# A change to a kernel

A Trainium2 kernel in raw Bass. Each change is traced through the code before it is run; then its result is given, and at the end why.

## The inputs

From the reference program:

~~~python
kernel_name = 'mk_adj_resnorm_d4_adj_256_89f9fb'
~~~

The reference program's inputs, by name, type and shape:

~~~text
x: float32 [16, 1024, 256]
adj: float32 [16, 1024, 1024]
L0_gnn_W_q: float32 [256, 256]
L0_gnn_W_k: float32 [256, 256]
L0_gnn_W_v: float32 [256, 256]
L0_gnn_W_e: float32 [8, 1]
L0_gnn_W_o: float32 [256, 256]
L1_gnn_gamma: float32 [256]
L1_gnn_beta: float32 [256]
L1_gnn_W_self: float32 [256, 256]
L1_gnn_W_neigh: float32 [256, 256]
L2_gnn_W_rel: float32 [256, 256]
L2_gnn_b_rel: float32 [256]
L2_gnn_W_root: float32 [256, 256]
L2_gnn_ln_gamma: float32 [256]
L2_gnn_ln_beta: float32 [256]
L3_gnn_eps: float32 [1]
L3_gnn_W1: float32 [256, 512]
L3_gnn_b1: float32 [512]
L3_gnn_W2: float32 [512, 256]
L3_gnn_b2: float32 [256]
~~~

## The kernel

This version passes the check below. Parts that the changes do not touch are left out, as marked.

~~~python
from contextlib import ExitStack
import concourse.bass as bass
from concourse import mybir
F32 = mybir.dt.float32
F32R = mybir.dt.float32r
BF16 = mybir.dt.bfloat16
I32 = mybir.dt.int32
ALU = mybir.AluOpType
ACT = mybir.ActivationFunctionType
AX = mybir.AxisListType
P = 128
LN_EPS = 1e-5
MASKED = -1e30
WE_FLOOR = 1e-12
KB = 1024
class Tally:
    def __init__(self, sem, per_batch, base=0):
        self.sem, self.per_batch, self.base = sem, per_batch, base
    def at(self, b, count):
        return b * self.per_batch + (self.base + count)
def gnn_stack_kernel(nc: bass.Bass, x, adj, W_qT, W_kT, W_vT, W_e, W_oT, L1_gamma, L1_beta, L1_W_self, L1_W_neigh,
                     L2_W_rel, L2_b_rel, L2_W_root, L2_gamma, L2_beta, L3_eps, L3_W1, L3_b1, L3_W2, L3_b2, out):
    B, N, D = x.shape
    H = W_e.shape[0]
    HD = D // H
    HID = L3_W1.shape[1]
    NT = N // P
    CT = D // P
    KT = HID // P
    HALF = 512
    NH = N // HALF
    TPH = HALF // P
    NP = NT // 2
    G = P // HD
    HG = H // G
    UNITS = NT * H
    GROUPS = UNITS // G
    ROW_SLOTS = 7
    DMA_HEADS = (2, 6)
    POOL_HEADS = H - len(DMA_HEADS)
    PT_SLOTS = 6
    AV_STEPS = ((0, 4), (4, 8))
    EARLY_ADJ = 3
    LAG = 2
    AV_LAG = LAG + G + 1
    OUT_LAG = AV_LAG + len(AV_STEPS)
    TURNS = UNITS + LAG + EARLY_ADJ
    SCALE = float(HD) ** -0.5
    TERMS = 3
    STACK = TERMS * G * 16
# ... lines 51 to 55 left out
    with ctx:
        place = [(nc.sbuf_base + 63) // 64 * 64]
        def at(name, offset, shape, dt):
            return nc.alloc_sbuf_tensor_at(name, shape, dt, offset=offset).ap()
        def sb(name, shape, dt=F32):
            size = 2 if dt == BF16 else 4
            for n in shape[1:]:
                size *= n
            offset = place[0]
            place[0] += (size + 63) // 64 * 64
            return at(name, offset, shape, dt)
        wq = sb("wq", [P, CT, D])
        wk = sb("wk", [P, CT, D])
        wv = sb("wv", [P, CT, D])
        wo = sb("wo", [P, CT, D])
        w_ns = sb("w_ns", [P, CT, 2, D])
        w_rel = sb("w_rel", [P, CT, D])
        w_root = sb("w_root", [P, CT, D])
        w1_hi = sb("w1_hi", [P, CT, HID], F32R)
        w1_lo = sb("w1_lo", [P, CT, HID], F32R)
        w2 = sb("w2", [P, KT, D])
        brel_bc = sb("brel_bc", [P, D])
        b2_bc = sb("b2_bc", [P, D])
        we_bc = sb("we_bc", [P, H])
        we_neg = sb("we_neg", [P, H])
        q_scale = sb("q_scale", [P, CT])
        side = sb("side", [P, H], I32)
        one_eps = sb("one_eps", [P, 1])
        gam = [sb(f"gam{i}", [P, CT]) for i in range(2)]
        bet = [sb(f"bet{i}", [P, CT]) for i in range(2)]
        b1 = sb("b1", [P, KT])
# ... lines 87 to 131 left out
        oT = at("oT", m + 60 * KB, [P, CT, N], F32)
        res = at("res", m, [P, NT, D], F32)
        cur = at("cur", m + 8 * KB, [P, NT, D], F32)
        xn = at("xn", m + 16 * KB, [P, NT, D], F32)
        xT = at("xT", m + 16 * KB, [P, CT, N], F32)
        nT = at("nT", m + 24 * KB, [P, CT, N], F32)
        hT_hi = at("hT_hi", m + 24 * KB, [P, CT, N], F32R)
        hT_lo = at("hT_lo", m, [P, CT, N], F32R)
        w1_raw = at("w1_raw", m, [P, CT, HID], F32)
        we_ge, we_sign, we_abs, we_floor, we_safe, we_inv, we_below = [at(f"we_step{i}", m + 8 * KB + 64 * i, [P, H], F32)
                                                                       for i in range(7)]
        eps_bc = at("eps_bc", m + 9 * KB, [P, 1], F32)
        y_out = [at("y_out0", m + 64 * KB, [P, TPH, D], F32), at("y_out1", m + 60 * KB, [P, TPH, D], F32)]
        z_hi = at("z_hi", m + 32 * KB, [P, NT, D], F32R)
        z_lo = at("z_lo", m + 40 * KB, [P, NT, D], F32R)
        pre = at("pre", m + 48 * KB, [P, NT, D], F32)
        soft = at("soft", m + 56 * KB, [P, NT, D], F32)
        x2d = at("x2d", m + 56 * KB, [P, NT, D], F32)
        uT = at("uT", m + 48 * KB, [P, KT, N], F32)
        def late_bank(k):
            return bank[(6, 4, 5, 7)[k % 4]]
        psum = ctx.enter_context(nc.psum_tensor("psum", [P, 8, HALF], F32))
        bank = [psum[:, i, :] for i in range(8)]
        def score_bank(n, half):
            return bank[2 * (n % 2) + half]
        def pT_bank(k):
            return bank[4 + k % 3]
        out_ps = bank[7][:, 0:P]
        rinv_ps = bank[7][:, P:2 * P]
        def score_pair(n):
            return psum[:, 2 * (n % 2):2 * (n % 2) + 2, :].rearrange("p a j -> p (a j)")
        def sem(name):
            return ctx.enter_context(nc.semaphore(name))
        def tally(name, per_batch, base=0):
            return Tally(sem(name), per_batch, base)
        MOVERS = "ADADADAD"
        def pool_rows(n):
            return n // H * POOL_HEADS + sum(h not in DMA_HEADS for h in range(n % H))
        def moves(who, k):
            return k // len(MOVERS) * MOVERS.count(who) + MOVERS[:k % len(MOVERS)].count(who)
        def moved_by(who, k):
            return MOVERS[k % len(MOVERS)] == who
        WEIGHT_DMAS = 15
        CONSTS = 4
        we_in = sem("we_in")
        we_steps = sem("we_steps")
        q_scaled = sem("q_scaled")
        projections_in = sem("projections_in")
        weights_in = sem("weights_in")
        consts = sem("consts")
        pool_passed = sem("pool_passed")
        dve_passed = sem("dve_passed")
        sp_passed = sem("sp_passed")
        w1_hi_done = sem("w1_hi_done")
        w1_lo_done = sem("w1_lo_done")
        ident_zero = sem("ident_zero")
        ident_done = sem("ident_done")
        x_in = tally("x_in", 32)
        adj_in = [tally(f"adj_in{i}", 16) for i in range(NP)]
        q_stacked = [tally(f"q_stacked{i}", 2 * STACK) for i in range(2)]
        k_stacked = tally("k_stacked", NH * STACK)
        out_stored = tally("out_stored", 32, base=32)
        xT_ps = tally("xT_ps", 4)
        xT_act = tally("xT_act", 2)
# ... lines 196 to 245 left out
        conv_b = tally("conv_b", NP)
        x2d_done = tally("x2d_done", NT)
        shift_steps = [tally(f"shift_steps{i}", 2 * NH) for i in range(2)]
        doubled = tally("doubled", 2 * NH)
        b2_added = tally("b2_added", NT)
        h_ps = tally("h_ps", 4)
        h_hi = tally("h_hi", 4)
        h_lo = tally("h_lo", 4)
        u_ps = tally("u_ps", KT * NH)
        u_act = tally("u_act", KT * NH // 2)
        u_dve = tally("u_dve", KT * NH // 2)
        y3_ps = tally("y3_ps", NP)
        y_done = tally("y_done", NT)
        def rows(t, pair):
            return t[:, 2 * pair:2 * pair + 2, :]
        def half_rows(t, half):
            return t[:, half * TPH:(half + 1) * TPH, :]
        def bank_pair(i):
            return bank[i][:, :].rearrange("p (t d) -> p t d", t=2)
        def over_pair(v):
            return v[:, :].unsqueeze(1).to_broadcast([P, 2, D])
        block = ctx.enter_context(nc.Block())
        @block.sync
        def _(sp):
            def load_projections():
                for dst, src in ((wq, W_qT), (wk, W_kT), (wv, W_vT)):
                    sp.dma_start(dst, src.rearrange("(t p) n -> p t n", p=P)).then_inc(projections_in, 16)
            def load_weights():
                n = 0
                for dst, src in ((wo, W_oT), (w_rel, L2_W_rel), (w_root, L2_W_root), (w1_raw, L3_W1), (w2, L3_W2)):
                    sp.dma_start(dst, src.rearrange("(t p) n -> p t n", p=P)).then_inc(weights_in, 16)
                    n += 1
                for i, src in enumerate((L1_W_neigh, L1_W_self)):
                    sp.dma_start(w_ns[:, :, i, :], src.rearrange("(t p) n -> p t n", p=P)).then_inc(weights_in, 16)
                    n += 1
                for dst, src in ((brel_bc, L2_b_rel), (b2_bc, L3_b2)):
                    sp.dma_start(dst, src.partition_broadcast(P)).then_inc(weights_in, 16)
                    n += 1
                sp.dma_start(eps_bc, L3_eps.partition_broadcast(P)).then_inc(weights_in, 16)
                n += 1
                with nc.allow_non_contiguous_dma("per-partition vectors of a few hundred values"):
                    for dst, src in ((gam[0], L1_gamma), (bet[0], L1_beta), (gam[1], L2_gamma), (bet[1], L2_beta),
                                     (b1, L3_b1)):
                        sp.dma_start(dst, src.rearrange("(t p) -> p t", p=P)).then_inc(weights_in, 16)
                        n += 1
                assert n == WEIGHT_DMAS
            def load_x(b):
                sp.dma_start(x0, x_t[b]).then_inc(x_in.sem, 16)
            def load_adj(b, v, i):
                sp.dma_start(rows(adj_n[v], i), adj_t[b][:, 2 * i:2 * i + 2, :]).then_inc(adj_in[i].sem, 16)
            def stack_k(b, v, half):
                for r in range(G):
                    for part, src in enumerate((k_hi[v], k_lo[v], k_hi[v])):
                        sp.dma_start(ks[HD * part:HD * (part + 1), half, r::G, :].bitcast(F32),
                                     src[HD * r:HD * (r + 1), :, half * HALF:(half + 1) * HALF].bitcast(F32))\
                            .then_inc(k_stacked.sem, 16)
            def stack_q(b, v, pair, quarters=range(G)):
                cols = slice(2 * P * pair, 2 * P * (pair + 1))
                for r in quarters:
                    for part, src in enumerate((q_hi[v], q_hi[v], q_lo[v])):
                        sp.dma_start(qs[v][HD * part:HD * (part + 1), pair % 2, r::G, :].bitcast(F32),
                                     src[HD * r:HD * (r + 1), :, cols].bitcast(F32))\
                            .then_inc(q_stacked[pair % 2].sem, 16)
            def store(b, half):
                sp.wait_ge(y_done.sem, y_done.at(b, TPH * (half + 1)))
                sp.dma_start(out_t[b][:, half * TPH:(half + 1) * TPH, :], y_out[half]).then_inc(out_stored.sem, 16)
            def batch(b, v, has_next):
                for t in range(NT):
                    sp.wait_ge(sided.sem, sided.at(b, 3 * t + 3))
                    sp.sem_inc(sp_passed)
                    for i, h in enumerate(DMA_HEADS):
                        n = H * t + h
                        if n >= ROW_SLOTS:
                            sp.wait_ge(pT_ps.sem, pT_ps.at(b, 2 * (n - ROW_SLOTS) + 2))
                        sp.sem_inc(sp_passed)
                        sp.dma_start(row[:, n % ROW_SLOTS, :], adj_sided[t % 2][:, bass.ds(shift[i], N)])\
                            .then_inc(row_in[i].sem, 16)
                        if t in (2, 4):
                            pair = t // 2 + 1
                            sp.wait_ge(scores.sem, scores.at(b, 2 * H * (pair - 1)))
                            stack_q(b, v, pair, (2 * i, 2 * i + 1))
                sp.wait_ge(bias_done.sem, bias_done.at(b, POOL_HEADS * (NT - 1)))
                sp.sem_inc(sp_passed)
                sp.wait_ge(row_in[1].sem, row_in[1].at(b, 16 * (NT - 1)))
                sp.sem_inc(sp_passed)
                load_x(b)
                if has_next:
                    sp.wait_ge(summed[0].sem, summed[0].at(b, NP))
                    load_x(b + 1)
                    sp.wait_ge(h_ps.sem, h_ps.at(b, CT))
                    sp.wait_ge(qk_hi.sem, qk_hi.at(b + 1, 8))
                    sp.wait_ge(qk_lo.sem, qk_lo.at(b + 1, 8))
                    stack_k(b + 1, 1 - v, 0)
                    for i in range(NP // 2):
                        load_adj(b + 1, 1 - v, i)
                    sp.wait_ge(h_ps.sem, h_ps.at(b, CT * NH))
                    stack_k(b + 1, 1 - v, 1)
                    sp.wait_ge(k_stacked.sem, k_stacked.at(b + 1, NH * STACK))
                    stack_q(b + 1, 1 - v, 0)
                    for i in range(NP // 2, NP):
                        load_adj(b + 1, 1 - v, i)
                    stack_q(b + 1, 1 - v, 1)
                for half in range(NH):
                    store(b, half)
# ... lines 350 to 397 left out
            def norm_shift(b, l, half):
                ts = slice(half * TPH, (half + 1) * TPH)
                pool.wait_ge(rstd_done[l].sem, rstd_done[l].at(b, half + 1))
                nc.gpsimd.tensor_tensor(mean_root[:, :, ts], mv[:, ts, 0:1].rearrange("p t o -> p o t")
                                        .to_broadcast([P, 2, TPH]), rstd[:, :, ts], ALU.mult)\
                    .then_inc(shift_steps[l].sem, 1)
                pool.wait_ge(shift_steps[l].sem, shift_steps[l].at(b, 2 * half + 1))
                pool.sem_inc(pool_passed)
                nc.gpsimd.tensor_scalar(neg_mean[:, :, ts], mean_root[:, :, ts], -1.0, 0.0, ALU.mult, ALU.add)\
                    .then_inc(shift_steps[l].sem, 1)
# ... lines 408 to 410 left out
            def no_edge(b, v, t):
                if t % 2 == 0:
                    pool.wait_ge(adj_in[t // 2].sem, adj_in[t // 2].at(b, 16))
                if t == 0:
                    pool.wait_ge(xT_ps.sem, xT_ps.at(b, 4))
                elif t >= 2:
                    pool.wait_ge(bias_done.sem, bias_done.at(b, POOL_HEADS * (t - 1)))
                    pool.wait_ge(row_in[1].sem, row_in[1].at(b, 16 * (t - 1)))
                pool.sem_inc(pool_passed)
                nc.gpsimd.tensor_scalar(adj_sided[t % 2][:, N:2 * N], adj_n[v][:, t, :], 0.0, -MASKED, ALU.is_equal,
                                        ALU.mult).then_inc(sided.sem, 1)
            def below(b, v, t):
                pool.wait_ge(sided.sem, sided.at(b, 3 * t + 1))
                nc.gpsimd.tensor_tensor(adj_sided[t % 2][:, 0:N], adj_n[v][:, t, :], adj_sided[t % 2][:, N:2 * N],
                                        ALU.subtract).then_inc(sided.sem, 1)
            def above(b, v, t):
                pool.wait_ge(sided.sem, sided.at(b, 3 * t + 2))
                nc.gpsimd.tensor_tensor(adj_sided[t % 2][:, N:2 * N], adj_n[v][:, t, :], adj_sided[t % 2][:, N:2 * N],
                                        ALU.add).then_inc(sided.sem, 1)
            def batch(b, v, has_next):
                for n in range(UNITS):
                    t, h = n // H, n % H
                    if h == 0:
                        pool.wait_ge(sided.sem, sided.at(b, 3 * t + 3))
                    if h not in DMA_HEADS:
                        if n >= ROW_SLOTS:
                            pool.wait_ge(pT_ps.sem, pT_ps.at(b, 2 * (n - ROW_SLOTS) + 2))
                        pool.sem_inc(pool_passed)
                        nc.gpsimd.tensor_copy(row[:, n % ROW_SLOTS, :], adj_sided[t % 2][:, bass.ds(shift[h], N)])\
                            .then_inc(bias_done.sem, 1)
                    if h % 2 == 1 and h < H - 1 and t + 1 < NT:
                        (no_edge, below, above)[h // 2](b, v, t + 1)
                for half in range(NH):
                    norm_root(b, 0, half)
                    norm_shift(b, 0, half)
                pool.wait_ge(shift_steps[0].sem, shift_steps[0].at(b, 2 * NH))
                pool.sem_inc(pool_passed)
                for t in range(NT):
                    nc.gpsimd.tensor_scalar(cur[:, t, :], res[:, t, :], rstd[:, 0, t:t + 1], neg_mean[:, 0, t:t + 1],
                                            ALU.mult, ALU.add).then_inc(x1_done.sem, 1)
                pool.wait_ge(dout_done.sem, dout_done.at(b, 1))
                pool.sem_inc(pool_passed)
                nc.gpsimd.tensor_scalar(deg0, deg, 0.0, 1.0, ALU.is_equal, ALU.mult).then_inc(deg_steps.sem, 1)
                pool.wait_ge(deg_steps.sem, deg_steps.at(b, 1))
                nc.gpsimd.tensor_tensor(deg1, deg, deg0, ALU.add).then_inc(deg_steps.sem, 1)
                pool.wait_ge(deg_steps.sem, deg_steps.at(b, 2))
                nc.gpsimd.tensor_tensor(degp, deg1, nhalf, ALU.pow).then_inc(deg_steps.sem, 1)
                pool.wait_ge(deg_steps.sem, deg_steps.at(b, 3))
                nc.gpsimd.tensor_tensor(s_deg, degp, deg0, ALU.subtract).then_inc(deg_steps.sem, 1)
                pool.wait_ge(deg_steps.sem, deg_steps.at(b, 4))
                pool.sem_inc(pool_passed)
                nc.gpsimd.tensor_scalar(ns_out, s_deg[:, 1, :], -1.0, 0.0, ALU.mult, ALU.add).then_inc(deg_steps.sem, 1)
                for half in range(NH):
                    norm_root(b, 1, half)
                for half in range(NH):
                    norm_shift(b, 1, half)
                    ts = slice(half * TPH, (half + 1) * TPH)
                    pool.wait_ge(shift_steps[1].sem, shift_steps[1].at(b, 2 * (half + 1)))
                    pool.sem_inc(pool_passed)
                    nc.gpsimd.tensor_scalar(root2[:, ts], rstd[:, 0, ts], 2.0, 0.0, ALU.mult, ALU.add)\
                        .then_inc(doubled.sem, 1)
                    nc.gpsimd.tensor_scalar(neg_mean2[:, ts], neg_mean[:, 0, ts], 2.0, 0.0, ALU.mult, ALU.add)\
                        .then_inc(doubled.sem, 1)
                    pool.wait_ge(doubled.sem, doubled.at(b, 2 * (half + 1)))
                    pool.sem_inc(pool_passed)
                    for t in range(half * TPH, (half + 1) * TPH):
                        nc.gpsimd.tensor_scalar(x2d[:, t, :], res[:, t, :], root2[:, t:t + 1], neg_mean2[:, t:t + 1],
                                                ALU.mult, ALU.add).then_inc(x2d_done.sem, 1)
                for half in range(NH):
                    norm_root(b, 2, half)
                pool.wait_ge(h_ps.sem, h_ps.at(b, 4))
                for t in range(NT):
                    nc.gpsimd.tensor_tensor(cur[:, t, :], cur[:, t, :], b2_bc, ALU.add).then_inc(b2_added.sem, 1)
                if has_next:
                    for step in (no_edge, below, above):
                        step(b + 1, 1 - v, 0)
                for half in range(NH):
                    norm_root(b, 3, half)
# ... lines 489 to 496 left out
        def _(act):
            nc.scalar.preload_act_table_set("natural_log_exp_and_others")
            act.wait_ge(q_scaled, G)
            def transpose_x(b):
                for k in (0, 2):
                    act.wait_ge(xT_ps.sem, xT_ps.at(b, k + 1))
                    nc.scalar.activation(xT[:, k % CT, (k // CT) * HALF:(k // CT + 1) * HALF], bank[k], ACT.Copy)\
                        .then_inc(xT_act.sem, 1)
            def project(b, first, hi):
                for k in range(4):
                    act.wait_ge(qk_ps.sem, qk_ps.at(b, first + k + 1))
                    scaled = q_scale[:, k // 2:k // 2 + 1] if first == 0 else 1.0
                    nc.scalar.activation(hi[:, k // 2, (k % 2) * HALF:(k % 2 + 1) * HALF], bank[first + k], ACT.Copy,
                                         scale=scaled).then_inc(qk_hi.sem, 1)
            def project_v(b):
                for k in (0, 2):
                    act.wait_ge(v_ps.sem, v_ps.at(b, k + 1))
                    nc.scalar.activation(rows(v_sb, k), bank_pair(4 + k), ACT.Copy).then_inc(v_act.sem, 1)
            def batch(b, v, has_next):
                def adjT_high(k):
                    act.wait_ge(adjT_ps.sem, adjT_ps.at(b, k + 1))
                    half, j = k // NT, k % NT
                    nc.scalar.activation(adjT_hi[v][:, half, j, :], late_bank(k),
                                         ACT.Identity, accum_out=d_part[:, 1, j, half:half + 1])\
                        .then_inc(adjT_hi_done.sem, 1)
# ... lines 522 to 553 left out
                def normalise(half):
                    act.wait_ge(shift_steps[0].sem, shift_steps[0].at(b, 2 * (half + 1)))
                    for t in range(half * TPH, (half + 1) * TPH):
                        nc.scalar.activation(xn[:, t, :], res[:, t, :], ACT.Identity, scale=rstd[:, 1, t:t + 1],
                                             bias=neg_mean[:, 1, t:t + 1]).then_inc(xn_done[0].sem, 1)
                for k in range(EARLY_ADJ, NT * NH):
                    adjT_high(k)
# ... lines 561 to 563 left out
                def norm_transposed(l, half, first):
                    k = CT * half
                    act.wait_ge(nT_ps[l].sem, nT_ps[l].at(b, k + 1))
                    nc.scalar.activation(nT[:, 0, half * HALF:(half + 1) * HALF], bank[first + k], ACT.Identity,
                                         scale=gam[l][:, 0:1], bias=bet[l][:, 0:1]).then_inc(nT_act[l].sem, 1)
                for half in range(NH):
                    norm_transposed(0, half, 0)
                for t in range(NT):
                    act.wait_ge(zs_ps.sem, zs_ps.at(b, t + 1))
                    nc.scalar.activation(pre[:, t, :], late_bank(t)[:, D:2 * D], ACT.Copy).then_inc(self_sb.sem, 1)
                    if t == 0:
                        act.wait_ge(deg_steps.sem, deg_steps.at(b, 4))
                    nc.scalar.activation(z_hi[:, t, :], late_bank(t)[:, 0:D], ACT.Copy, scale=s_deg[:, 0, t:t + 1])\
                        .then_inc(z_hi_done[0].sem, 1)
                for t in range(NT):
# ... lines 579 to 582 left out
                    act.wait_ge(exp_done.sem, exp_done.at(b, t + 1))
                    nc.scalar.activation(soft[:, t, :], soft[:, t, :], ACT.Ln, bias=1.0).then_inc(ln_done.sem, 1)
                    if t == NT - 2:
                        norm_transposed(1, 0, 4)
                for half in range(NH):
                    if half == 1:
                        norm_transposed(1, 1, 4)
                    for i in range(half * NP // NH, (half + 1) * NP // NH):
                        act.wait_ge(z2_ps.sem, z2_ps.at(b, i + 1))
                        nc.scalar.activation(rows(z_hi, i), bank_pair(i), ACT.Copy).then_inc(z_hi_done[1].sem, 1)
                if has_next:
                    transpose_x(b + 1)
                    project(b + 1, 0, q_hi[1 - v])
                act.wait_ge(conv_ps.sem, conv_ps.at(b, NP))
                for i in range(NP):
                    act.wait_ge(x3_done.sem, x3_done.at(b, 2 * i + 2))
                    nc.scalar.activation(rows(z_hi, i), rows(cur, i), ACT.Copy).then_inc(z_hi_done[2].sem, 1)
                if has_next:
                    project(b + 1, 4, k_hi[1 - v])
                for k in range(CT * NH):
                    act.wait_ge(h_ps.sem, h_ps.at(b, k + 1))
                    nc.scalar.activation(hT_hi[:, k % 2, (k // 2) * HALF:(k // 2 + 1) * HALF], bank[k], ACT.Copy)\
                        .then_inc(h_hi.sem, 1)
                for k in range(0, KT * NH, 2):
                    act.wait_ge(u_ps.sem, u_ps.at(b, k + 1))
                    nc.scalar.activation(uT[:, k % KT, (k // KT) * HALF:(k // KT + 1) * HALF], bank[4 + k % 4][:, :],
                                         ACT.Relu, bias=b1[:, k % KT:k % KT + 1]).then_inc(u_act.sem, 1)
                if has_next:
                    project_v(b + 1)
            transpose_x(0)
            project(0, 0, q_hi[0])
            project(0, 4, k_hi[0])
            project_v(0)
            act.wait_ge(weights_in, 16 * WEIGHT_DMAS)
            nc.scalar.activation(w1_hi, w1_raw, ACT.Copy).then_inc(w1_hi_done, 1)
            with act.Fori(0, B - 2, 2) as b:
                batch(b, 0, True)
                batch(b + 1, 1, True)
            batch(B - 2, 0, True)
            batch(B - 1, 1, False)
        @block.vector
        def _(dve):
            nc.vector.memset(row_sum, 0.0).then_inc(summed[3].sem, NP)
            nc.vector.memset(row_inv, 0.0).then_inc(out_stored.sem, 32)
            dve.wait_ge(we_in, 16)
            nc.vector.tensor_scalar(we_ge, we_bc, 0.0, 2.0, ALU.is_ge, ALU.mult).then_inc(we_steps, 1)
            dve.wait_ge(we_steps, 1)
            nc.vector.tensor_scalar(we_sign, we_ge, -1.0, 0.0, ALU.add, ALU.add).then_inc(we_steps, 1)
            nc.vector.tensor_scalar(we_below, we_ge, -0.5 * N, float(N), ALU.mult, ALU.add).then_inc(we_steps, 1)
            dve.wait_ge(we_steps, 3)
            nc.vector.tensor_copy(side, we_below).then_inc(we_steps, 1)
            nc.vector.tensor_tensor(we_abs, we_bc, we_sign, ALU.mult).then_inc(we_steps, 1)
            dve.wait_ge(we_steps, 5)
            nc.vector.tensor_scalar(we_floor, we_abs, WE_FLOOR, 0.0, ALU.max, ALU.add).then_inc(we_steps, 1)
            dve.wait_ge(we_steps, 6)
            nc.vector.tensor_tensor(we_safe, we_floor, we_sign, ALU.mult).then_inc(we_steps, 1)
            dve.wait_ge(we_steps, 7)
            nc.vector.tensor_scalar(we_neg, we_safe, -1.0, 0.0, ALU.mult, ALU.add).then_inc(we_steps, 1)
            nc.vector.reciprocal(we_inv, we_safe).then_inc(we_steps, 1)
            dve.wait_ge(we_steps, 9)
            for r in range(G):
                nc.vector.tensor_scalar(q_scale[HD * r:HD * (r + 1), :], we_inv[HD * r:HD * (r + 1), r::G], SCALE, 0.0,
                                        ALU.mult, ALU.add).then_inc(q_scaled, 1)
            dve.wait_ge(q_scaled, G)
            def transpose_x(b):
                for k in (1, 3):
                    dve.wait_ge(xT_ps.sem, xT_ps.at(b, k + 1))
                    nc.vector.tensor_copy(xT[:, k % CT, (k // CT) * HALF:(k // CT + 1) * HALF], bank[k])\
                        .then_inc(xT_dve.sem, 1)
            def project(b, first, hi, lo):
                for k in range(4):
                    dve.wait_ge(qk_hi.sem, qk_hi.at(b, first + k + 1))
                    cols = slice((k % 2) * HALF, (k % 2 + 1) * HALF)
                    scaled = q_scale[:, k // 2:k // 2 + 1] if first == 0 else 1.0
                    nc.vector.scalar_tensor_tensor(lo[:, k // 2, cols], bank[first + k], scaled,
                                                   hi[:, k // 2, cols].bitcast(F32), ALU.mult, ALU.subtract)\
                        .then_inc(qk_lo.sem, 1)
            def project_v(b):
                for k in (1, 3):
                    dve.wait_ge(v_ps.sem, v_ps.at(b, k + 1))
                    nc.vector.tensor_copy(rows(v_sb, k), bank_pair(4 + k)).then_inc(v_dve.sem, 1)
            def batch(b, v, has_next):
                def adjT_low(k):
                    dve.wait_ge(adjT_hi_done.sem, adjT_hi_done.at(b, k + 1))
                    half, j = k // NT, k % NT
                    nc.vector.tensor_tensor(adjT_lo[:, half, j, :], late_bank(k),
                                            adjT_hi[v][:, half, j, :].bitcast(F32), ALU.subtract)\
                        .then_inc(adjT_lo_done.sem, 1)
# ... lines 671 to 707 left out
                def row_stats(l, i, ts=None):
                    dve.wait_ge(summed[l].sem, summed[l].at(b, i + 1))
                    for t in ts or (2 * i, 2 * i + 1):
                        nc.vector.bn_stats(bn6[:, t, :], res[:, t, :]).then_inc(bn_done[l].sem, 1)
                def row_moments(l, half):
                    dve.wait_ge(bn_done[l].sem, bn_done[l].at(b, TPH * (half + 1)))
                    dve.sem_inc(dve_passed)
                    for t in range(half * TPH, (half + 1) * TPH):
                        nc.vector.bn_aggr(mv[:, t, :], bn6[:, t, :]).then_inc(mv_done[l].sem, 1)
                def normalise(l, half, kind, dst, done):
                    dve.wait_ge(rstd_done[l].sem, rstd_done[l].at(b, half + 1))
                    for i in range(TPH):
                        t = half * TPH + i
                        nc.vector.tensor_scalar(dst[:, i, :], res[:, t, :], mv[:, t, 0:1], rstd[:, kind, t:t + 1],
                                                ALU.subtract, ALU.mult).then_inc(done.sem, 1)
                def norm_transposed(l, half, first):
                    k = CT * half + 1
                    dve.wait_ge(nT_ps[l].sem, nT_ps[l].at(b, k + 1))
                    nc.vector.tensor_scalar(nT[:, 1, half * HALF:(half + 1) * HALF], bank[first + k],
                                            gam[l][:, 1:2], bet[l][:, 1:2], ALU.mult, ALU.add)\
                        .then_inc(nT_dve[l].sem, 1)
                dve.wait_ge(x_in.sem, x_in.at(b, 32))
                for i in range(NP):
                    dve.wait_ge(y0_ps.sem, y0_ps.at(b, i + 1))
                    nc.vector.tensor_tensor(rows(res, i), bank_pair(i), rows(x0, i), ALU.add).then_inc(summed[0].sem, 1)
                    row_stats(0, i)
                    if i % 2:
# ... lines 735 to 753 left out
                def add_softplus(t):
                    dve.wait_ge(relu_done.sem, relu_done.at(b, t + 1))
                    dve.wait_ge(ln_done.sem, ln_done.at(b, t + 1))
                    nc.vector.tensor_tensor(res[:, t, :], pre[:, t, :], soft[:, t, :], ALU.add).then_inc(summed[1].sem, 1)
                    row_stats(1, t, (t,))
                for t in range(NT):
                    dve.wait_ge(agg_ps.sem, agg_ps.at(b, t + 1))
                    nc.vector.scalar_tensor_tensor(pre[:, t, :], bank[t % 4][:, 0:D], ns_out[:, t:t + 1], pre[:, t, :],
                                                   ALU.mult, ALU.add).then_inc(pre_done.sem, 1)
                    if t >= 1:
                        add_softplus(t - 1)
# ... lines 765 to 776 left out
                def z2_low(i):
                    dve.wait_ge(z_hi_done[1].sem, z_hi_done[1].at(b, i + 1))
                    nc.vector.tensor_tensor(rows(z_lo, i), bank_pair(i), rows(z_hi, i).bitcast(F32), ALU.subtract)\
                        .then_inc(z_lo_done[1].sem, 1)
# ... lines 781 to 804 left out
                    nc.vector.tensor_tensor(rows(z_lo, i), rows(cur, i), rows(z_hi, i).bitcast(F32), ALU.subtract)\
                        .then_inc(z_lo_done[2].sem, 1)
                if has_next:
                    project(b + 1, 4, k_hi[1 - v], k_lo[1 - v])
                for k in range(CT * NH):
                    dve.wait_ge(h_hi.sem, h_hi.at(b, k + 1))
                    cols = slice((k // 2) * HALF, (k // 2 + 1) * HALF)
                    nc.vector.tensor_tensor(hT_lo[:, k % 2, cols], bank[k], hT_hi[:, k % 2, cols].bitcast(F32),
                                            ALU.subtract).then_inc(h_lo.sem, 1)
                for k in range(1, KT * NH, 2):
                    dve.wait_ge(u_ps.sem, u_ps.at(b, k + 1))
                    nc.vector.tensor_scalar(uT[:, k % KT, (k // KT) * HALF:(k // KT + 1) * HALF], bank[4 + k % 4],
                                            b1[:, k % KT:k % KT + 1], 0.0, ALU.add, ALU.max).then_inc(u_dve.sem, 1)
                for i in range(NP):
                    dve.wait_ge(b2_added.sem, b2_added.at(b, 2 * i + 2))
                    dve.wait_ge(y3_ps.sem, y3_ps.at(b, i + 1))
                    nc.vector.tensor_tensor(rows(res, i), bank_pair(i), rows(cur, i), ALU.add)\
                        .then_inc(summed[3].sem, 1)
                    row_stats(3, i)
                    if i % 2:
                        row_moments(3, i // 2)
                        normalise(3, i // 2, 0, y_out[i // 2], y_done)
                if has_next:
                    project_v(b + 1)
            transpose_x(0)
            project(0, 0, q_hi[0], q_lo[0])
            project(0, 4, k_hi[0], k_lo[0])
            project_v(0)
            dve.wait_ge(weights_in, 16 * WEIGHT_DMAS)
            dve.wait_ge(w1_hi_done, 1)
            nc.vector.tensor_tensor(w1_lo, w1_raw, w1_hi.bitcast(F32), ALU.subtract).then_inc(w1_lo_done, 1)
            with dve.Fori(0, B - 2, 2) as b:
                batch(b, 0, True)
                batch(b + 1, 1, True)
            batch(B - 2, 0, True)
            batch(B - 1, 1, False)
        @block.tensor
        def _(pe):
            def split_product(dst, lhs_hi, lhs_lo, rhs_hi, rhs_lo, start, stop):
                nc.tensor.matmul(dst, lhs_hi, rhs_lo, start=start, stop=False)
                nc.tensor.matmul(dst, lhs_hi, rhs_hi, start=False, stop=False)
                return nc.tensor.matmul(dst, lhs_lo, rhs_hi, start=False, stop=stop)
            def rows_transposed(src, half, first, done):
                for c in range(CT):
                    for j in range(TPH):
                        last = nc.tensor.transpose(bank[first + half * CT + c][:, j * P:(j + 1) * P],
                                                   src[:, half * TPH + j, c * P:(c + 1) * P], ident)
                    last.then_inc(done.sem, 1)
            def transpose_x(b):
                pe.wait_ge(x_in.sem, x_in.at(b, 16))
                for half in range(NH):
                    rows_transposed(x0, half, 0, xT_ps)
            def project(b, k, w):
                for c in range(CT):
                    last = nc.tensor.matmul(bank[k], w[:, c, k % 4 // 2 * P:(k % 4 // 2 + 1) * P],
                                            xT[:, c, k % 2 * HALF:(k % 2 + 1) * HALF], start=c == 0, stop=c == CT - 1)
                last.then_inc(qk_ps.sem, 1)
            def project_v(b):
                for i in range(NP):
                    for t in (2 * i, 2 * i + 1):
                        for c in range(CT):
                            last = nc.tensor.matmul(bank[4 + i][:, (t % 2) * D:(t % 2 + 1) * D],
                                                    xT[:, c, t * P:(t + 1) * P], wv[:, c, :],
                                                    start=c == 0, stop=c == CT - 1)
                    last.then_inc(v_ps.sem, 1)
            def batch(b, v, has_next):
                pe.wait_ge(k_stacked.sem, k_stacked.at(b, NH * STACK))
                pe.wait_ge(summed[3].sem, summed[3].at(b, 0))
                def transpose_adj(k):
# ... lines 874 to 878 left out
                        pe.wait_ge(pT_dve.sem, pT_dve.at(b, moves("D", 2 * UNITS - 2 + k)))
                    if k >= 4:
                        pe.wait_ge(adjT_lo_done.sem, adjT_lo_done.at(b, k - 3))
                    for i in range(TPH):
                        last = nc.tensor.transpose(late_bank(k)[:, i * P:(i + 1) * P],
                                                   adj_n[v][:, half * TPH + i, j * P:(j + 1) * P], ident)
                    last.then_inc(adjT_ps.sem, 1)
                for n in range(TURNS):
                    if n < UNITS:
# ... lines 888 to 893 left out
                        for half in range(NH):
                            last = nc.tensor.matmul(score_bank(n, half),
                                                    qs[v][0:TERMS * HD, pair % 2, h, t % 2 * P:(t % 2 + 1) * P],
                                                    ks[0:TERMS * HD, half, h, :], start=True, stop=True)
                        last.then_inc(scores.sem, 1)
                    if n == LAG:
                        pe.wait_ge(v_act.sem, v_act.at(b, 2))
# ... lines 901 to 905 left out
                            pe.wait_ge(pT_dve.sem, pT_dve.at(b, moves("D", 2 * G * (g + 1))))
# ... lines 907 to 915 left out
                    if 0 <= g < GROUPS and step == len(AV_STEPS) - 1:
                        pe.wait_ge(rinv_done.sem, rinv_done.at(b, g + 1))
                        for r in range(G):
                            u = G * g + r
                            last = nc.tensor.matmul(rinv_ps[HD * r:HD * (r + 1), :],
                                                    row_inv[:, u:u + 1].to_broadcast([P, HD]), ident,
                                                    start=True, stop=True)
                        last.then_inc(av.sem, 1)
                    if LAG <= n < UNITS + LAG:
                        u = n - LAG
# ... lines 926 to 930 left out
                                pe.wait_ge(pT_dve.sem, pT_dve.at(b, moves("D", k - 2)))
# ... lines 932 to 939 left out
                for i in range(NP):
# ... lines 941 to 947 left out
                    for k in range(3 + 2 * i, 5 + 2 * i if i < NP - 1 else NT * NH):
                        transpose_adj(k)
                def aggregate(dst, t, start, z_ready=None):
                    for j in range(NT):
                        if z_ready is not None:
                            pe.wait_ge(z_ready.sem, z_ready.at(b, j + 1))
                        half, rws = t // TPH, slice(t % TPH * P, (t % TPH + 1) * P)
                        last = split_product(dst, adjT_hi[v][:, half, j, rws], adjT_lo[:, half, j, rws], z_hi[:, j, :],
                                             z_lo[:, j, :], start and j == 0, j == NT - 1)
                    return last
# ... lines 958 to 960 left out
                for t in range(NT):
# ... lines 962 to 968 left out
                    for c in range(CT):
                        last = nc.tensor.matmul(late_bank(t), nT[:, c, t * P:(t + 1) * P],
                                                w_ns[:, c, :, :].rearrange("p a d -> p (a d)"),
                                                start=c == 0, stop=c == CT - 1)
                    last.then_inc(zs_ps.sem, 1)
                for t in range(NT):
                    if t >= 4:
                        pe.wait_ge(pre_done.sem, pre_done.at(b, t - 3))
                    if t == NT - 1:
                        pe.wait_ge(xn_done[1].sem, xn_done[1].at(b, TPH))
                        rows_transposed(xn, 0, 4, nT_ps[1])
                    aggregate(bank[t % 4][:, 0:D], t, True, z_lo_done[0] if t == 0 else None).then_inc(agg_ps.sem, 1)
                def root(i, t):
                    for c in range(CT):
                        nc.tensor.matmul(bank[4 + i][:, (t % 2) * D:(t % 2 + 1) * D], nT[:, c, t * P:(t + 1) * P],
                                         w_root[:, c, :], start=c == 0, stop=False)
                for half in range(NH):
# ... lines 986 to 992 left out
                    for i in range(half * NP // NH, (half + 1) * NP // NH):
                        for t in (2 * i, 2 * i + 1):
                            for c in range(CT):
                                last = nc.tensor.matmul(bank[i][:, (t % 2) * D:(t % 2 + 1) * D],
                                                        nT[:, c, t * P:(t + 1) * P], w_rel[:, c, :],
                                                        start=c == 0, stop=c == CT - 1)
                        last.then_inc(z2_ps.sem, 1)
                    for i in range(half * NP // NH, (half + 1) * NP // NH):
                        root(i, 2 * i)
# ... lines 1002 to 1004 left out
                for i in range(NP):
                    for t in (2 * i, 2 * i + 1):
# ... lines 1007 to 1009 left out
                        last = aggregate(dst, t, False)
                    last.then_inc(conv_ps.sem, 1)
                if has_next:
                    pe.wait_ge(xT_act.sem, xT_act.at(b + 1, 2))
# ... lines 1014 to 1022 left out
                for k in range(CT * NH):
# ... lines 1024 to 1028 left out
                    for i in range(TPH):
                        last = nc.tensor.matmul(bank[k][:, i * P:(i + 1) * P], cur[:, half * TPH + i, feats], diag_eps,
                                                start=False, stop=i == TPH - 1)
                    last.then_inc(h_ps.sem, 1)
                if has_next:
                    pe.wait_ge(qk_lo.sem, qk_lo.at(b + 1, 8))
                for k in range(KT * NH):
                    half, o = k // KT, k % KT
                    if o == 0:
                        pe.wait_ge(h_lo.sem, h_lo.at(b, CT * (half + 1)))
                    if k >= 4:
                        pe.wait_ge((u_act, u_dve)[k % 2].sem, (u_act, u_dve)[k % 2].at(b, (k - 4) // 2 + 1))
                    for c in range(CT):
                        outs, cols = slice(o * P, (o + 1) * P), slice(half * HALF, (half + 1) * HALF)
                        last = split_product(bank[4 + k % 4], w1_hi[:, c, outs], w1_lo[:, c, outs], hT_hi[:, c, cols],
                                             hT_lo[:, c, cols], c == 0, c == CT - 1)
                    last.then_inc(u_ps.sem, 1)
                for i in range(NP):
                    if i % (NP // NH) == 0:
                        half = i // (NP // NH)
                        pe.wait_ge(u_act.sem, u_act.at(b, (half + 1) * KT // 2))
                        pe.wait_ge(u_dve.sem, u_dve.at(b, (half + 1) * KT // 2))
                    for t in (2 * i, 2 * i + 1):
                        for c in range(KT):
                            last = nc.tensor.matmul(bank[i][:, (t % 2) * D:(t % 2 + 1) * D],
                                                    uT[:, c, t * P:(t + 1) * P], w2[:, c, :],
                                                    start=c == 0, stop=c == KT - 1)
                    last.then_inc(y3_ps.sem, 1)
                if has_next:
                    project_v(b + 1)
            pe.wait_ge(ident_done, 1)
            transpose_x(0)
            pe.wait_ge(projections_in, 3 * 16)
            pe.wait_ge(xT_act.sem, xT_act.at(0, 2))
            pe.wait_ge(xT_dve.sem, xT_dve.at(0, 2))
            for k in range(8):
                project(0, k, (wq, wk)[k // 4])
            pe.wait_ge(qk_lo.sem, qk_lo.at(0, 8))
            project_v(0)
            pe.wait_ge(consts, CONSTS)
            pe.wait_ge(weights_in, 16 * WEIGHT_DMAS)
            pe.wait_ge(w1_lo_done, 1)
            with pe.Fori(0, B - 2, 2) as b:
                batch(b, 0, True)
                batch(b + 1, 1, True)
            batch(B - 2, 0, True)
            batch(B - 1, 1, False)
_INS = ["x", "adj", "L0_gnn_W_q", "L0_gnn_W_k", "L0_gnn_W_v", "L0_gnn_W_e", "L0_gnn_W_o", "L1_gnn_gamma",
        "L1_gnn_beta", "L1_gnn_W_self", "L1_gnn_W_neigh", "L2_gnn_W_rel", "L2_gnn_b_rel", "L2_gnn_W_root",
        "L2_gnn_ln_gamma", "L2_gnn_ln_beta", "L3_gnn_eps", "L3_gnn_W1", "L3_gnn_b1", "L3_gnn_W2", "L3_gnn_b2"]
_TRANSPOSED = ("L0_gnn_W_q", "L0_gnn_W_k", "L0_gnn_W_v", "L0_gnn_W_o")
def kernel(**inputs):
# ... lines 1081 to 1086 left out
    for name in _INS:
# ... lines 1088 to 1090 left out
        args.append(nc.dram_tensor(f"in_{name}_dram", a.shape, _mybir.dt.from_np(a.dtype), kind="ExternalInput").ap())
    shape = tuple(inputs["x"].shape)
    args.append(nc.dram_tensor("out_0_dram", shape, _mybir.dt.from_np(_np.dtype("float32")), kind="ExternalOutput").ap())
# ... lines 1094 to 1097 left out
~~~

## The check

Each version is built for the chip and then run in the instruction-level simulator with its race detector on. The run must end, and the outputs must be finite and agree with the reference within bounds. A version can fail by a data race, a semaphore race, a deadlock, NaN or inf, wrong values, a read of memory that it has not written, or a refusal by the build. The simulator fills memory that was never written with NaN and refuses most reads of bytes that still belong to an earlier tile.

## Change 1, to the kernel above

~~~diff
--- before.py
+++ after.py
@@ -73,7 +73,8 @@
         w_root = sb("w_root", [P, CT, D])
         w1_hi = sb("w1_hi", [P, CT, HID], F32R)
         w1_lo = sb("w1_lo", [P, CT, HID], F32R)
-        w2 = sb("w2", [P, KT, D])
+        w2_hi = sb("w2_hi", [P, KT, D], F32R)
+        w2_lo = sb("w2_lo", [P, KT, D], F32R)
         brel_bc = sb("brel_bc", [P, D])
         b2_bc = sb("b2_bc", [P, D])
         we_bc = sb("we_bc", [P, H])
@@ -138,6 +139,7 @@
         hT_hi = at("hT_hi", m + 24 * KB, [P, CT, N], F32R)
         hT_lo = at("hT_lo", m, [P, CT, N], F32R)
         w1_raw = at("w1_raw", m, [P, CT, HID], F32)
+        w2_raw = at("w2_raw", m + 4 * KB, [P, KT, D], F32)
         we_ge, we_sign, we_abs, we_floor, we_safe, we_inv, we_below = [at(f"we_step{i}", m + 8 * KB + 64 * i, [P, H], F32)
                                                                        for i in range(7)]
         eps_bc = at("eps_bc", m + 9 * KB, [P, 1], F32)
@@ -147,7 +149,9 @@
         pre = at("pre", m + 48 * KB, [P, NT, D], F32)
         soft = at("soft", m + 56 * KB, [P, NT, D], F32)
         x2d = at("x2d", m + 56 * KB, [P, NT, D], F32)
-        uT = at("uT", m + 48 * KB, [P, KT, N], F32)
+        uT_hi = at("uT_hi", m + 48 * KB, [P, KT, N], F32R)
+        u_raw = at("u_raw", m + 32 * KB, [P, KT, N], F32)
+        uT_lo = at("uT_lo", m + 32 * KB, [P, KT, N], F32R)
         def late_bank(k):
             return bank[(6, 4, 5, 7)[k % 4]]
         psum = ctx.enter_context(nc.psum_tensor("psum", [P, 8, HALF], F32))
@@ -182,8 +186,8 @@
         pool_passed = sem("pool_passed")
         dve_passed = sem("dve_passed")
         sp_passed = sem("sp_passed")
-        w1_hi_done = sem("w1_hi_done")
-        w1_lo_done = sem("w1_lo_done")
+        w12_hi_done = sem("w12_hi_done")
+        w12_lo_done = sem("w12_lo_done")
         ident_zero = sem("ident_zero")
         ident_done = sem("ident_done")
         x_in = tally("x_in", 32)
@@ -252,8 +256,10 @@
         h_hi = tally("h_hi", 4)
         h_lo = tally("h_lo", 4)
         u_ps = tally("u_ps", KT * NH)
+        u_hi = tally("u_hi", KT * NH)
         u_act = tally("u_act", KT * NH // 2)
         u_dve = tally("u_dve", KT * NH // 2)
+        u_lo = tally("u_lo", KT * NH)
         y3_ps = tally("y3_ps", NP)
         y_done = tally("y_done", NT)
         def rows(t, pair):
@@ -272,7 +278,7 @@
                     sp.dma_start(dst, src.rearrange("(t p) n -> p t n", p=P)).then_inc(projections_in, 16)
             def load_weights():
                 n = 0
-                for dst, src in ((wo, W_oT), (w_rel, L2_W_rel), (w_root, L2_W_root), (w1_raw, L3_W1), (w2, L3_W2)):
+                for dst, src in ((wo, W_oT), (w_rel, L2_W_rel), (w_root, L2_W_root), (w1_raw, L3_W1), (w2_raw, L3_W2)):
                     sp.dma_start(dst, src.rearrange("(t p) n -> p t n", p=P)).then_inc(weights_in, 16)
                     n += 1
                 for i, src in enumerate((L1_W_neigh, L1_W_self)):
@@ -603,10 +609,14 @@
                     act.wait_ge(h_ps.sem, h_ps.at(b, k + 1))
                     nc.scalar.activation(hT_hi[:, k % 2, (k // 2) * HALF:(k // 2 + 1) * HALF], bank[k], ACT.Copy)\
                         .then_inc(h_hi.sem, 1)
-                for k in range(0, KT * NH, 2):
+                for k in range(KT * NH):
                     act.wait_ge(u_ps.sem, u_ps.at(b, k + 1))
-                    nc.scalar.activation(uT[:, k % KT, (k // KT) * HALF:(k // KT + 1) * HALF], bank[4 + k % 4][:, :],
-                                         ACT.Relu, bias=b1[:, k % KT:k % KT + 1]).then_inc(u_act.sem, 1)
+                    cols = slice((k // KT) * HALF, (k // KT + 1) * HALF)
+                    nc.scalar.activation(uT_hi[:, k % KT, cols], bank[4 + k % 4][:, :], ACT.Relu,
+                                         bias=b1[:, k % KT:k % KT + 1]).then_inc(u_hi.sem, 1)
+                    if k % 2 == 0:
+                        nc.scalar.activation(u_raw[:, k % KT, cols], bank[4 + k % 4][:, :], ACT.Relu,
+                                             bias=b1[:, k % KT:k % KT + 1]).then_inc(u_act.sem, 1)
                 if has_next:
                     project_v(b + 1)
             transpose_x(0)
@@ -614,7 +624,8 @@
             project(0, 4, k_hi[0])
             project_v(0)
             act.wait_ge(weights_in, 16 * WEIGHT_DMAS)
-            nc.scalar.activation(w1_hi, w1_raw, ACT.Copy).then_inc(w1_hi_done, 1)
+            nc.scalar.activation(w1_hi, w1_raw, ACT.Copy).then_inc(w12_hi_done, 1)
+            nc.scalar.activation(w2_hi, w2_raw, ACT.Copy).then_inc(w12_hi_done, 1)
             with act.Fori(0, B - 2, 2) as b:
                 batch(b, 0, True)
                 batch(b + 1, 1, True)
@@ -811,10 +822,19 @@
                     cols = slice((k // 2) * HALF, (k // 2 + 1) * HALF)
                     nc.vector.tensor_tensor(hT_lo[:, k % 2, cols], bank[k], hT_hi[:, k % 2, cols].bitcast(F32),
                                             ALU.subtract).then_inc(h_lo.sem, 1)
-                for k in range(1, KT * NH, 2):
-                    dve.wait_ge(u_ps.sem, u_ps.at(b, k + 1))
-                    nc.vector.tensor_scalar(uT[:, k % KT, (k // KT) * HALF:(k // KT + 1) * HALF], bank[4 + k % 4],
-                                            b1[:, k % KT:k % KT + 1], 0.0, ALU.add, ALU.max).then_inc(u_dve.sem, 1)
+                def u_low(k):
+                    dve.wait_ge((u_act, u_dve)[k % 2].sem, (u_act, u_dve)[k % 2].at(b, k // 2 + 1))
+                    dve.wait_ge(u_hi.sem, u_hi.at(b, k + 1))
+                    cols = slice((k // KT) * HALF, (k // KT + 1) * HALF)
+                    nc.vector.tensor_tensor(uT_lo[:, k % KT, cols], u_raw[:, k % KT, cols],
+                                            uT_hi[:, k % KT, cols].bitcast(F32), ALU.subtract).then_inc(u_lo.sem, 1)
+                for k in range(0, KT * NH, 2):
+                    u_low(k)
+                    dve.wait_ge(u_hi.sem, u_hi.at(b, k + 2))
+                    nc.vector.tensor_scalar(u_raw[:, (k + 1) % KT, (k // KT) * HALF:(k // KT + 1) * HALF],
+                                            bank[4 + (k + 1) % 4], b1[:, (k + 1) % KT:(k + 1) % KT + 1], 0.0, ALU.add,
+                                            ALU.max).then_inc(u_dve.sem, 1)
+                    u_low(k + 1)
                 for i in range(NP):
                     dve.wait_ge(b2_added.sem, b2_added.at(b, 2 * i + 2))
                     dve.wait_ge(y3_ps.sem, y3_ps.at(b, i + 1))
@@ -831,8 +851,9 @@
             project(0, 4, k_hi[0], k_lo[0])
             project_v(0)
             dve.wait_ge(weights_in, 16 * WEIGHT_DMAS)
-            dve.wait_ge(w1_hi_done, 1)
-            nc.vector.tensor_tensor(w1_lo, w1_raw, w1_hi.bitcast(F32), ALU.subtract).then_inc(w1_lo_done, 1)
+            dve.wait_ge(w12_hi_done, 2)
+            nc.vector.tensor_tensor(w1_lo, w1_raw, w1_hi.bitcast(F32), ALU.subtract).then_inc(w12_lo_done, 1)
+            nc.vector.tensor_tensor(w2_lo, w2_raw, w2_hi.bitcast(F32), ALU.subtract).then_inc(w12_lo_done, 1)
             with dve.Fori(0, B - 2, 2) as b:
                 batch(b, 0, True)
                 batch(b + 1, 1, True)
@@ -1037,6 +1058,7 @@
                     if o == 0:
                         pe.wait_ge(h_lo.sem, h_lo.at(b, CT * (half + 1)))
                     if k >= 4:
+                        pe.wait_ge(u_hi.sem, u_hi.at(b, k - 3))
                         pe.wait_ge((u_act, u_dve)[k % 2].sem, (u_act, u_dve)[k % 2].at(b, (k - 4) // 2 + 1))
                     for c in range(CT):
                         outs, cols = slice(o * P, (o + 1) * P), slice(half * HALF, (half + 1) * HALF)
@@ -1046,13 +1068,12 @@
                 for i in range(NP):
                     if i % (NP // NH) == 0:
                         half = i // (NP // NH)
-                        pe.wait_ge(u_act.sem, u_act.at(b, (half + 1) * KT // 2))
-                        pe.wait_ge(u_dve.sem, u_dve.at(b, (half + 1) * KT // 2))
+                        pe.wait_ge(u_lo.sem, u_lo.at(b, (half + 1) * KT))
                     for t in (2 * i, 2 * i + 1):
                         for c in range(KT):
-                            last = nc.tensor.matmul(bank[i][:, (t % 2) * D:(t % 2 + 1) * D],
-                                                    uT[:, c, t * P:(t + 1) * P], w2[:, c, :],
-                                                    start=c == 0, stop=c == KT - 1)
+                            last = split_product(bank[i][:, (t % 2) * D:(t % 2 + 1) * D],
+                                                 uT_hi[:, c, t * P:(t + 1) * P], uT_lo[:, c, t * P:(t + 1) * P],
+                                                 w2_hi[:, c, :], w2_lo[:, c, :], c == 0, c == KT - 1)
                     last.then_inc(y3_ps.sem, 1)
                 if has_next:
                     project_v(b + 1)
@@ -1067,7 +1088,7 @@
             project_v(0)
             pe.wait_ge(consts, CONSTS)
             pe.wait_ge(weights_in, 16 * WEIGHT_DMAS)
-            pe.wait_ge(w1_lo_done, 1)
+            pe.wait_ge(w12_lo_done, 2)
             with pe.Fori(0, B - 2, 2) as b:
                 batch(b, 0, True)
                 batch(b + 1, 1, True)
~~~

### Trace

Step 1. Hunks in order.
- `w2` becomes `w2_hi` and `w2_lo`, both F32R.
- `w2_raw` is placed at m+4K.
- `uT` becomes `uT_hi` (F32R, m+48K), with `u_raw` and `uT_lo` both at m+32K.
- `w1_hi_done` and `w1_lo_done` become `w12_*`.
- New tallies are `u_hi` and `u_lo`, each KT*NH per batch.
- The SP load now targets `w2_raw`.
- ACT writes `uT_hi` for every k, and `u_raw` for even k.
- ACT's prologue adds the `w2_hi` copy.
- DVE writes `u_raw` for odd k and `uT_lo` for every k.
- DVE's prologue waits for 2 and makes `w2_lo`.
- PE adds a `u_hi` wait before reusing a u bank, waits on `u_lo` before y3, turns y3 into `split_product`, and its prologue waits for 2.

Step 2. Sizes. `bank_pair` splits 512 columns into two of D, so D=256 and CT=2. `xT_ps` counts 4 = CT*NH, so NH=2, N=1024, NT=8, NP=4. The w1 slot of 4 KiB and the old `uT` span of 48..64K against `y_out1` at 60K fit HID=512, so KT=4. A smaller value of HID would only shrink the buffers below. `w2_raw` = 4*256*4 = 4 KiB, at m+4K..8K. It meets neither `w1_raw` (0..4K), `we_step` (from 8K) nor `eps_bc` (9K). `u_raw`/`uT_lo` = 16 KiB, at 32..48K. `uT_hi` is at 48..64K.

Step 3. Space. `w2` took 4 KiB and the pair takes 8 KiB, so growth is 4 KiB and the m region keeps its top at 68K. The buffers in lines 87 to 131 are left out, so the total cannot be formed. The verdict cannot rest on it.

Step 4. Can someone write m+4K..8K before `w2_lo` is made? ACT and DVE write `xT` at 16K and up, `v_sb` at an unseen place, and q/k at unseen places. The semaphores that end the use of `w1_raw` were renamed at every place of use, and the renames touch only ACT, DVE and PE. So Pool and SP never waited on the semaphores that end the use of `w1_raw`, and their early row writes cannot have lain on m..4K. PE starts batch 0 only after `pe.wait_ge(w12_lo_done, 2)`, so everything that follows scores is later. `res` and `hT_lo` come far later. Whether an unseen buffer begins exactly at m+4K is not printed; nothing printed does.

Step 5. Prologue counts. ACT increments `w12_hi_done` twice, after `weights_in` reaches its full 16*15. With the full count of all fifteen DMAs waited for, `w2_raw` has landed. DVE waits for 2, then reads `w1_hi` and `w2_hi`, and increments `w12_lo_done` twice; PE waits for 2. WEIGHT_DMAS remains 15 because only a destination changed. `w2_hi` and `w2_lo` are written before the first batch. The counts agree.

Step 6. `u_raw` overlays `z_hi` (32..40K) and `z_lo` (40..48K). Are these still read by the third aggregation? The h matmuls precede the u matmuls on PE, and MATMULs complete in program order. ACT writes `u_raw[0]` after `u_ps` >= 1, hence after all h matmuls. DVE's own reads of `z_hi` gave `z_lo` and precede `h_lo`; PE's `h_lo` wait precedes `u_ps`. `hT_lo` comes after `h_hi`, which follows `h_ps`, so the chain holds. DVE's first odd write waits `u_hi` >= 2, which ACT gives after `u_ps` >= 2. The direct `u_ps` wait that was removed is thereby covered.

Step 7. `uT_hi` by ACT now covers the odd channels at 52..56K and 60..64K, formerly DVE's. Old tenants are `pre`, `soft` and `x2d`. ACT waits for every `x3_done` up to 8 before `z_hi[2]`. The lines that read `x2d` are in the left-out part, but `u_ps` follows `h_lo`, the last DVE step of the h phase. The even channels by ACT already needed the same state for 48..52K and 56..60K. `soft` is last seen in the L1 sum and `pre` in the L2 sum, long before. No conflict is found.

Step 8. Trips of the u loop. k=0: PE fills bank 4, `u_ps`=1; ACT reads it twice, giving `u_hi`=1 and `u_act`=1. DVE `u_low(0)` waits `u_act` 1 and `u_hi` 1, then `u_lo`=1. k=1: ACT gives `u_hi`=2; DVE then reads bank 5, giving `u_dve`=1. ACT and DVE never read bank 5 together, since `u_hi` is awaited with its full k+2. `u_low(1)` waits `u_dve` 1, its own increment from an issued instruction, which also closes the same-engine read after write that VectorE needs.
Middle, k=4: PE waits `u_hi` >= 1 and `u_act` >= 1, so both reads of bank 4 are over. k=5: `u_hi` >= 2 and `u_dve` >= 1.
Last, k=7: `u_hi` >= 4 and `u_dve` >= 2, then bank 7. DVE ends with `u_hi` 8, `u_dve` 4, `u_act` 4, `u_lo` 8. These match the tallies 8, 4, 4, 8 per batch.

Step 9. Could it deadlock? PE at k=4 needs `h_lo` 4, given before DVE's u loop. PE at k=7 needs `u_dve` 2, from DVE's odd write for k=3, which needs only `u_hi` 4, hence `u_ps` 4. Nothing in that chain needs k=7. No cycle exists.

Step 10. `uT_lo` over `u_raw` in place: one `tensor_tensor` reads and writes equal addresses in the same order, one element at a time, both 4 bytes. The two-port split that harms overlapping copies does not exist for `tensor_tensor`, as the Trainium skill states in its VectorE page. Exact overlap is safe here.

Step 11. y3. For i=0, PE waits `u_lo` >= 4: four lows, and through them `u_hi` 4. Tiles t=0..3 use columns 0..511 (half 0). At i=2 it waits for 8. While i=0,1 run, ACT and DVE write columns 512..1023 only, so reads and writes are disjoint. Each `split_product` starts at c==0 and stops at c==3; `start` on the odd t clears the bank's bits, but the even t's group is already complete. All three operands are F32R, written as F32R by ACT or DVE. hi*lo + hi*hi + lo*hi gives w2*u up to lo*lo, so values stay close.

Step 12. Who reuses 32..48K next? `project_v(b+1)` on PE follows y3, so ACT and DVE write `v_sb` after it. Banks 4..7 were drained, since `u_lo` 8 implies `u_act` 4, `u_dve` 4 and `u_hi` 8. SP's `store` of half 1 waits for all `y_done`, which follows y3, before the next batch's row DMAs. Pool ends with `norm_root(b, 3, half)`, whose wait is left out; its input statistics come from y3 sums. `y_out1` at 60..64K is normalised after `y3_ps` 4, so `uT_hi` is spent; `y_out0` at 64K is outside.

Step 13. Weighing. No fault follows from the printed lines. The riskiest new access is `u_raw` over `z_hi`/`z_lo`, closed by `act.wait_ge(u_ps.sem, u_ps.at(b, k + 1))` together with PE's in-order completion; next is the second bank read, closed by the added `u_hi` wait on PE. What remains is 4 KiB of unseen space and unseen placements. The forecast is a pass.

Verdict before the run: it passes the check (chance of passing: 86 in 100).

### Result

The version passed the check. It also gave the right result on a Trainium2 chip.

## Why change 1 passed

A near version failed with a data race:

~~~text
PsumBankConflict: PSUM bank conflict (core 0): DVE READ(psum) and the earlier Activation READ(psum) both use PSUM bank 5, partitions 0-31, and nothing orders them: the earlier instruction is Activation instruction #267 and engine DVE is only synchronized with Activation instructions through #266.
Prior Instruction I-3866 : ACT Activation wait:S[u_ps]>=R[Activation_tmp_3704] out=[dt.float32r@uT_hi_142_set+1024:[[4096, 128], [1, 512]]] in=[dt.float32@psum_set+2560:[[4096, 128], [1, 512]], dt.float32@b1_71_set+1:[[4, 128], [1, 1]], 1, 0] func=ActivationFunctionType.Relu  update:S[u_hi]++1
[cut]
~~~

From that version to this one:

~~~diff
--- before.py
+++ after.py
@@ -831,5 +831,5 @@
                 for k in range(0, KT * NH, 2):
                     u_low(k)
-                    dve.wait_ge(u_ps.sem, u_ps.at(b, k + 2))
+                    dve.wait_ge(u_hi.sem, u_hi.at(b, k + 2))
                     nc.vector.tensor_scalar(u_raw[:, (k + 1) % KT, (k // KT) * HALF:(k // KT + 1) * HALF],
                                             bank[4 + (k + 1) % 4], b1[:, (k + 1) % KT:(k + 1) % KT + 1], 0.0, ALU.add,
~~~

The change could most easily have broken at the odd u banks. ACT now reads every bank for `uT_hi`, and DVE reads the odd ones again for `u_raw`. In the kernel before, `range(0, KT * NH, 2)` on ACT and `range(1, KT * NH, 2)` on DVE gave each u bank one reader, so `u_ps` was enough.

The line that holds it now is `dve.wait_ge(u_hi.sem, u_hi.at(b, k + 2))`. ACT's increment for chunk k+1 is on the activation itself, so its bank read has finished before DVE starts. The even banks are safe because ACT alone reads them, and `u_low` reads only SBUF.

The near version waited on `u_ps` for k + 2 there. That shows PE has filled bank 5, but not that ACT has left it. Its message names Activation #267: bank 5, output `uT_hi`+1024, `S[u_hi]++1`, so chunk 1. DVE was ordered only through #266, likely the `u_raw` write of chunk 0 that `u_low(0)` waits for.

The deciding rule is in the Trainium skill's PSUM page: two engines may not use the same bank and quadrant at once, reads against reads included. The message applies the same rule. The page's measurements say such a collision raises an error and mostly returns wrong data; the near version on the chip was not run.

The trace in hindsight. The deciding step is 8: DVE and ACT never read bank 5 together, since `u_hi` is awaited. Step 13 ranks it poorly, naming PE's `u_hi` wait for the second bank read rather than DVE's.

Step 9, "needs only `u_hi` 4": `u_low(2)`, ahead on the same queue, also waits for `u_act` 2, which ACT issues before `u_hi` 4; no cycle follows. Step 11, "All three operands": there are four, `uT_hi`, `uT_lo`, `w2_hi`, `w2_lo`. Step 7's list of old tenants omits `oT` and `y_out1`, which are also placed at 60K, and its `x3_done` 8 is awaited only before ACT's last `z_hi` copy of that loop, since copy i waits for 2i + 2.

Step 4 infers from m..4K and cannot speak for 4K..8K. Steps 3, 4, 7 and 12 rest partly on left-out lines. The pass settles the space total and shows no checked conflict in those overlays. The message's strides confirm KT*N = 4096 and KT = 4.

To carry over. When a change makes a second engine read a PSUM bank, check that the later reader is ordered after the completion of the earlier read, as here by a wait on that read's own increment; a wait on the matmul that filled the bank does not order two reads.
